# A change to a kernel

A Trainium2 kernel in Tile for eight cores. Each change is traced through the code before it is run; then its result is given, and at the end why.

## The kernel

This version passes the check below.

~~~python
from contextlib import ExitStack
import numpy as np
from concourse import bass, mybir
from concourse.masks import make_identity
BF = mybir.dt.bfloat16
F32 = mybir.dt.float32
I32 = mybir.dt.int32
ACT = mybir.ActivationFunctionType
ALU = mybir.AluOpType
AX = mybir.AxisListType
ET = mybir.EngineType
T, D = 512, 256
L = 8
N = T // L
SWEEPS = 3
S0, G0 = 1, 4
TOL = 2.0 ** -8
GROUPS = [list(range(8))]
def input_shard_spec():
    return {
        "x": (("core_a", "core_b", "hbm"), None, None),
        "cond_1024": (("core_a", "core_b", "hbm"), None),
    }
def kernel(tc, ins, outs):
    nc = tc.nc
    out = outs[0]
    x, cond = ins["x"], ins["cond_1024"]
    with ExitStack() as es:
        pool = es.enter_context(tc.sbuf_pool(name="const", bufs=1))
        sb = es.enter_context(tc.sbuf_pool(name="work", bufs=3))
        ps = es.enter_context(tc.psum_pool(name="ps", bufs=1))
        xt = pool.tile([128, 4, D], BF, name="xt")
        wx0 = pool.tile([128, 2, 1024], BF, name="wx0")
        wh0 = pool.tile([128, 2, 1024], BF, name="wh0")
        w1 = pool.tile([128, 4, 512], BF, name="w1")
        wx1 = pool.tile([128, 2, 256], BF, name="wx1")
        wh1 = pool.tile([128, 2, 256], BF, name="wh1")
        rowsA = pool.tile([128, 128], BF, name="rowsA")
        rowsB = pool.tile([128, 128], BF, name="rowsB")
        ct = pool.tile([128, 2], BF, name="ct")
        idt = pool.tile([128, 128], BF, name="idt")
        idts = pool.tile([128, 128], BF, name="idts")
        warm = pool.tile([128, 1], F32, name="warm")
        zeros = pool.tile([128, 128], BF, name="zeros")
        row = lambda a: a.rearrange("(m p) -> m p", p=128)
        nc.vector.memset(zeros[:], 0.0)
        with tc.manual_schedule(engines={ET.Pool}):
            nc.gpsimd.memset(rowsA[:], 0.0)
            nc.gpsimd.dma_start(out=rowsA[0:8, :], in_=row(ins["L0_cond_b"]))
            make_identity(nc, idt[:])
            nc.gpsimd.memset(rowsB[:], 0.0)
        with tc.manual_schedule(engines={ET.SP, ET.Activation}):
            def columns(w, n, m, e):
                cols = slice(m * 128, e * 128)
                nc.sync.dma_start(out=w[:, :, cols], in_=ins[n].rearrange("(k p) m -> p k m", p=128)[:, :, cols])
            nc.scalar.activation(warm[:], zeros[:, 0:1], ACT.Sigmoid)
            xj = x[0].rearrange("(p j) d -> p j d", j=4)
            nc.sync.dma_start(out=xt[:, 1:3], in_=xj[:, 1:3])
            columns(wx0, "L0_cond_Wx", 6, 8)
            columns(wx0, "L0_cond_Wx", 0, 2)
            columns(wx0, "L0_cond_Wx", 2, 4)
            nc.sync.dma_start(out=xt[:, 0:4:3], in_=xj[:, 0:4:3])
            columns(wx0, "L0_cond_Wx", 4, 6)
            for m in (6, 0, 2, 4):
                columns(wh0, "L0_cond_Wh", m, m + 2)
            nc.sync.dma_start(out=w1[:], in_=ins["L1_cond_w_W"].rearrange("(k p) m -> p k m", p=128))
            nc.sync.dma_start(out=wx1[:], in_=ins["L1_cond_wx_W"].rearrange("(k p) m -> p k m", p=128))
            nc.sync.dma_start(out=wh1[:], in_=ins["L1_cond_wh_W"].rearrange("(k p) m -> p k m", p=128))
        ones = pool.tile([128, 1], BF, name="ones")
        nc.gpsimd.memset(ones[:], 1.0)
        slot = lambda s: (s - S0) % L
        xT = pool.tile([128, 2, L, N], BF, name="xT")
        xW = pool.tile([128, L, 8, N], BF, name="xW")
        ind = pool.tile([128, 8, 128], BF, name="ind")
        HB, GH, CB = ([None] + [pool.tile([128, 2, N + 2], BF, name=f"{n}{p}") for p in range(1, SWEEPS + 1)]
                      for n in ("HB", "GH", "CB"))
        START, END = slice(1, N + 1), slice(2, N + 2)
        PIECES = [(0, 2), (2, 1), (3, 1), (4, 1), (5, 1), (6, 1), (7, 1)]
        Y = [pool.tile([n * N, D], BF, name=f"Y{s}") for s, n in PIECES]
        every = [pool.tile([n * N, 8, D], BF, name=f"every{s}") for s, n in PIECES]
        bA = pool.tile([128, 8], F32, name="bA")
        mx = pool.tile([1, 1], F32, name="mx")
        mxs = pool.tile([1, 8], F32, name="mxs")
        sl = lambda m: slice(m * 128, (m + 1) * 128)
        GATE = {"g": 6, "i": 0, "f": 2, "o": 4}
        def mm(dst, w, rhs):
            nc.tensor.matmul(dst, w, rhs, start=False, stop=True, skip_group_check=True)
        def inject(dst, src, w=None):
            nc.tensor.matmul(dst, idt[:] if w is None else w, src, start=True, stop=False, skip_group_check=True)
        with tc.manual_schedule(engines={ET.PE, ET.Activation, ET.DVE, ET.Pool}):
            nc.vector.tensor_copy(ind[:], idt[:, 0:8].unsqueeze(2).to_broadcast([128, 8, 128]))
            for p in range(1, SWEEPS + 1):
                nc.gpsimd.memset(CB[p][:, :, 1:2], 0.0)
            halves = lambda a: a[:].rearrange("p (c h) -> p h c", h=2)
            for h in range(2):
                nc.gpsimd.tensor_copy(halves(idts)[:, h], halves(idt)[:, 1 - h])
            ys = [pool.tile([128, 2, 2, N], BF, name=f"y{s}") for s, n in PIECES[:-1]]
            lasts = {n: pool.tile([128, 2, 2, N], BF, name=f"last_{n}") for n in ("x2", "zh", "ut")}
            for y in [*ys[1:], *lasts.values()]:
                nc.gpsimd.memset(y[:, :, 1], 0.0)
            with nc.allow_non_contiguous_dma(reason="256 values"):
                nc.gpsimd.dma_start(out=ct[:], in_=cond[0].rearrange("(k p) -> p k", p=128))
            nc.gpsimd.dma_start(out=rowsB[0:4, :], in_=row(ins["L1_cond_w_b"]))
            nc.gpsimd.dma_start(out=rowsB[4:6, :], in_=row(ins["L1_cond_wh_b"]))
            nc.gpsimd.dma_start(out=rowsB[6:8, :], in_=row(ins["L1_cond_wx_b"]))
            wt = ps.tile([128, 128], F32, name="wt", tag="o")
            for i in range(18):
                nc.tensor.matmul(wt[:], zeros[:], zeros[:], start=True, stop=True)
            tps, TURNS = {}, ((0,), (1,), (2, 3))
            def x_turn(i, tags):
                js = TURNS[i]
                if len(tags) == 1:
                    both = ps.tile([128, 2, len(js), 128], BF, name="tp", tag=tags)
                for k in range(2):
                    tps[i, k] = both[:, k] if len(tags) == 1 else ps.tile([128, len(js), 128], BF, name="tp", tag=tags[k])[:]
                    for e, j in enumerate((l + S0) % 4 for l in js):
                        nc.tensor.transpose(tps[i, k][:, e], xt[:, j, k * 128:(k + 1) * 128], (idt if j else idts)[:])
            def x_copy(eng, i, k, hss=(0, 1)):
                js = TURNS[i]
                h = slice(hss[0], hss[-1] + 1)
                dst = xT[:, k].rearrange("p (h j) c -> p h j c", j=4)[:, h, js[0]:js[-1] + 1]
                (nc.vector.tensor_copy if eng == "v" else nc.scalar.copy)(
                    dst, tps[i, k].rearrange("p j (c h) -> p h j c", h=2)[:, h])
            x_turn(0, "fo")
            x_turn(1, "zi")
            for i in range(2):
                for k in range(2):
                    x_copy("vs"[k], i, k, [0])
            for k in range(2):
                x_copy("v", 1, k, [1])
            blocks = {}
            def x_block(key, steps, ms, tag):
                blocks[key] = ps.tile([128, len(ms), len(steps), N], F32, name="pt", tag=tag), steps, ms[0]
            def x_bias(key, ms, start=True):
                pt, steps, m0 = blocks[key]
                nc.tensor.matmul(pt[:, ms[0] - m0:ms[-1] + 1 - m0], rowsA[:], ind[:, ms[0]:ms[-1] + 1, 0:len(steps) * N],
                                 start=start, stop=not start, skip_group_check=True)
            def x_part(key, ms, bias="first"):
                if bias == "first":
                    x_bias(key, ms)
                pt, steps, m0 = blocks[key]
                for k in range(2):
                    for m in ms:
                        nc.tensor.matmul(pt[:, m - m0], wx0[:, k, sl(m)], xT[:, k, steps[0]:steps[-1] + 1, :],
                                         start=(bias in ("last", "none") and k == 0 and m == ms[0]), stop=(k == 1),
                                         skip_group_check=True)
                if bias == "last":
                    x_bias(key, ms, start=False)
            def evac(eng, key, ms=None, es=None):
                pt, steps, m0 = blocks[key]
                ms, es = ms or range(m0, m0 + pt.shape[1]), es or range(len(steps))
                m, e = slice(ms[0], ms[-1] + 1), slice(es[0], es[-1] + 1)
                dst = xW[:, steps[0] + e.start:steps[0] + e.stop, m, :].rearrange("p s m c -> p m s c")
                src = pt[:, ms[0] - m0:ms[-1] + 1 - m0, e, :]
                if eng == "a":
                    for j in range(len(ms)):
                        nc.scalar.activation(dst[:, j], src[:, j], ACT.Identity, bias=bA[:, ms[j]:ms[j] + 1])
                elif eng == "b":
                    bias = bA[:, m].unsqueeze(2).unsqueeze(3).to_broadcast([128, len(ms), len(es), N])
                    nc.vector.tensor_tensor(dst, src, bias, ALU.add)
                else:
                    (nc.vector.tensor_copy if eng == "v" else nc.scalar.copy)(dst, src)
            COLS = {n: range(m, m + 2) for n, m in GATE.items()}
            IF, OG = range(0, 4), range(4, 8)
            E0, E1 = range(0, 1), range(1, 2)
            def direct(s, gates, bias="first"):
                for n in gates:
                    if (n, s) not in blocks:
                        x_block((n, s), [s], COLS[n], n)
                    x_part((n, s), COLS[n], bias)
            def beside(tick, place):
                match tick, place:
                    case 1, "o":
                        x_turn(2, "t")
                        x_part("fo1", COLS["o"], "there")
                        x_copy("s", 2, 0, [0])
                    case 1, "c":
                        x_copy("v", 2, 1, [0])
                        evac("b", "i01")
                        for n in "gifo":
                            x_block((n, 2), [2], COLS[n], n)
                            x_bias((n, 2), COLS[n])
                        direct(2, "gifo", "there")
                    case 1, "th":
                        early("o", "fo1")
                        evac("s", ("g", 2))
                        evac("s", ("i", 2))
                    case 1, "h":
                        evac("v", ("f", 2))
                        evac("v", ("o", 2))
                        evac("b", "fo1")
                    case 2, "o":
                        x_block("fo0", [0], range(2, 6), "QP")
                        x_part("fo0", range(2, 6), "none")
                    case 2, "pe":
                        direct(3, "gifo")
                        x_block("og2", [4, 5], OG, "R")
                        x_part("og2", OG, "none")
                    case 2, "so":
                        evac("s", ("g", 3))
                    case 2, "c":
                        evac("b", "fo0")
                    case 2, "th":
                        evac("s", ("i", 3))
                        evac("s", ("f", 3))
                    case 2, "h":
                        evac("v", ("o", 3))
                        evac("b", "og2", es=E0)
                        for k in range(2):
                            x_copy("v", 2, k, [1])
                    case 3, "pe":
                        x_block("if2", [4, 5], IF, "z")
                        x_part("if2", IF, "none")
                        x_block("og3", [6, 7], OG, "QP")
                        x_part("og3", OG, "none")
                    case 3, "c":
                        evac("b", "if2", es=E0)
                    case 3, "th":
                        evac("a", "og3", COLS["g"])
                    case 3, "h":
                        evac("b", "og2", es=E1)
                        evac("b", "if2", es=E1)
                    case 4, "pe":
                        x_block("if3", [6, 7], IF, "t")
                        x_part("if3", IF, "none")
                    case 4, "so":
                        evac("a", "og3", COLS["o"])
                    case 4, "u":
                        evac("b", "if3", es=E0)
                    case 5, "c":
                        evac("b", "if3", COLS["i"], E1)
                    case 6, "c":
                        evac("b", "if3", COLS["f"], E1)
                    case 5, "so":
                        for B in (*HB[1:], *GH[1:]):
                            nc.gpsimd.tensor_copy(B[:, :, 1:2], ct[:].unsqueeze(2))
            def inject_gate(n, s):
                bank = ps.tile([128, 2, N], F32, name=f"p{n}", tag=n)
                inject(bank[:], xW[:, slot(s), GATE[n]:GATE[n] + 2, :])
                return bank
            def inject_r():
                R = ps.tile([128, 2, N], F32, name="R", tag="R")
                inject(R[:], ind[:, 0:2, 0:N], rowsB[:])
                return R
            tile = lambda name: sb.tile([128, 2, N], BF, name=name)
            steps = []
            st = (None, None, None)
            for p in range(SWEEPS):
                if p > 0:
                    st = tuple(B[p][:, :, START] for B in (HB, CB, GH))
                for s in range(S0 if p == 0 else 0, L):
                    if s == L - 1:
                        new = tuple(B[p + 1][:, :, END] for B in (HB, CB, GH))
                    else:
                        new = tuple(tile(n)[:] for n in ("hn", "cn", "gn"))
                    if p == 0 and s < G0:
                        new = (new[0] if s > S0 else None, new[1], None)
                    steps.append((s, st, new, p == SWEEPS - 1, p > 0 or s >= G0))
                    st = new
            gap = {i: (B, sb.tile([128, 2, N - 1], BF, name=f"dd{i}"), sb.tile([128, 2, N - 1], BF, name=f"d2{i}"))
                   for i, B in enumerate((HB, CB, GH))}
            def gap_diff(i):
                B, dd, _ = gap[i]
                nc.vector.tensor_tensor(dd[:], B[SWEEPS - 1][:, :, 2:N + 1], B[SWEEPS][:, :, 2:N + 1], ALU.subtract)
            def gap_square(i):
                _, dd, d2 = gap[i]
                nc.vector.tensor_tensor(d2[:], dd[:], dd[:], ALU.mult)
            HELD = len(PIECES) - 3, slice(3 * N // 4, N)
            def store(eng, q, rows):
                s, n = PIECES[q]
                dst = out.rearrange("r (c s) d -> s c r d", s=L)
                for e in range(n):
                    r0, r1 = max(rows.start, e * N), min(rows.stop, (e + 1) * N)
                    eng.dma_start(out=dst[s + e, r0 - e * N:r1 - e * N], in_=every[q][r0:r1])
            def send(cc, q):
                cuts = [slice(0, N // 2), slice(N // 2, N)] if q == len(PIECES) - 1 else [slice(0, PIECES[q][1] * N)]
                incs = [cc.remote_dma_broadcast_einops(every[q][a], Y[q][a], remote_sem=cc.sems[q + i], repeat="R p d -> S p R d")
                        for i, a in enumerate(cuts)]
                for i, a in enumerate(cuts):
                    cc.wait_inc(cc.sems[q + i], incs[i], acquire=[every[q][a]])
                    if q == HELD[0]:
                        store(nc.sync, q, slice(0, HELD[1].start))
                    elif q == HELD[0] + 1:
                        store(nc.sync, q, slice(0, N // 2))
                        store(nc.sync, q, slice(N // 2, N))
                    else:
                        store(nc.sync, q, a)
            gt0 = {n: sb.tile([128, 2, 2, N], BF, name=f"s{n}01") for n in "gi"} | {n: sb.tile([128, 2, 1, N], BF, name=f"s{n}1") for n in "fo"}
            def early(n, key):
                pt, _, m0 = blocks[key]
                for j, m in enumerate(COLS[n]):
                    nc.scalar.activation(gt0[n][:, j], pt[:, m - m0], ACT.Tanh if n == "g" else ACT.Sigmoid, bias=bA[:, m:m + 1])
            x_block("g01", [0, 1], COLS["g"], "QP")
            x_block("i01", [0, 1], COLS["i"], "R")
            x_block("fo1", [1], range(2, 6), "z")
            x_part("g01", COLS["g"], "none")
            blocks["b"] = ps.tile([128, 8], F32, name="bt", tag="g")
            nc.tensor.matmul(blocks["b"][:], rowsA[:], idt[:, 0:8], start=True, stop=True)
            nc.vector.tensor_copy(bA[:], blocks["b"][:])
            for k in range(2):
                x_copy("v", 0, k, [1])
            x_part("i01", COLS["i"], "none")
            early("g", "g01")
            early("i", "i01")
            evac("b", "g01")
            x_part("fo1", COLS["f"], "none")
            early("f", "fo1")
            nt = len(steps)
            with tc.collective(replica_groups=GROUPS, shared_outs=[e[:] for e in every] + [mxs[:]], sems=len(PIECES) + 2) as cc:
                banks = x2 = pend = R = None
                copies, out_y, parts = [], [], [None, None]
                def product(dst, w, rhs):
                    for m in range(2):
                        for k in range(2):
                            mm(dst[:, m], w(k, m), rhs[:, k])
                RX, RG = (lambda k, m: w1[:, k, sl(m)]), (lambda k, m: w1[:, 2 + k, sl(m)])
                ZX, ZG = (lambda k, m: w1[:, k, sl(2 + m)]), (lambda k, m: w1[:, 2 + k, sl(2 + m)])
                QG, PX = (lambda k, m: wh1[:, k, sl(m)]), (lambda k, m: wx1[:, k, sl(m)])
                def emit_y(s):
                    q = next((i for i, (a, n) in enumerate(PIECES) if a + n - 1 == s), None)
                    if q is None:
                        return
                    n = PIECES[q][1]
                    if s == L - 2:
                        tp = [ps.tile([128, 128], BF, name=f"tpo{k}", tag="ft"[k])[:] for k in range(2)]
                    else:
                        tp_all = ps.tile([128, D], BF, name="tpo", tag="t")
                        tp = [tp_all[:, k * 128:(k + 1) * 128] for k in range(2)]
                    for k in range(2):
                        nc.tensor.transpose(tp[k], ys[q][:, k], idt[:])
                    if s == L - 2:
                        return [lambda eng, k=k: eng(Y[q][:, k * 128:(k + 1) * 128], tp[k][0:n * N]) for k in range(2)] + [lambda: send(cc, q)]
                    def copy(eng):
                        eng(Y[q][:], tp_all[0:n * N])
                        send(cc, q)
                    copies.append(copy)
                for tick in range(nt):
                    gru = tick > 0 and steps[tick - 1][4]
                    s, (h, c, _), (hn, cn, _), _, _ = steps[tick]
                    gt = {}
                    for n in "gifo":
                        beside(tick, n)
                        if h is None:
                            gt[n] = gt0[n][:, :, tick if n in "gi" else 0]
                            continue
                        product(banks[n], lambda k, m: wh0[:, k, sl(GATE[n] + m)], h)
                        gt[n] = tile(f"s{n}")[:]
                        nc.scalar.activation(gt[n], banks[n][:], ACT.Tanh if n == "g" else ACT.Sigmoid)
                    beside(tick, "pe")
                    beside(tick, "so")
                    if pend is not None:
                        pend()
                        pend = None
                    if c is None:
                        nc.vector.tensor_tensor(cn, gt["i"], gt["g"], ALU.mult)
                    else:
                        t1, t2 = tile("t1"), tile("t2")
                        nc.vector.tensor_tensor(t1[:], gt["i"], gt["g"], ALU.mult)
                        nc.vector.tensor_tensor(t2[:], gt["f"], c, ALU.mult)
                        if out_y:
                            out_y.pop()()
                        nc.vector.tensor_tensor(cn, t1[:], t2[:], ALU.add)
                    beside(tick, "c")
                    if gru:
                        s1, (_, _, g), (_, _, gn), emit, _ = steps[tick - 1]
                        if R is None:
                            R = inject_r()
                        product(R, RX, x2)
                        QP = ps.tile([128, 4, N], F32, name="QP", tag="QP")
                        if tick == nt - 1:
                            for part in parts:
                                product(R, RG, part)
                            P = ps.tile([128, 2, N], F32, name="P", tag="g")
                            inject(QP[:, 0:2], ind[:, 4:6, 0:N], rowsB[:])
                            product(QP, QG, g)
                        else:
                            P = QP[:, 2:4]
                            inject(QP[:], ind[:, 4:8, 0:N], rowsB[:])
                            product(QP[:, 2:4], PX, x2)
                            if g is not None:
                                product(R, RG, g)
                                product(QP, QG, g)
                        Z = ps.tile([128, 2, N], F32, name="Z", tag="z")
                        inject(Z[:], ind[:, 2:4, 0:N], rowsB[:])
                        product(Z, ZX, x2)
                        if g is not None:
                            product(Z, ZG, g)
                        if tick > 1 and steps[tick - 2][3]:
                            emit_y(steps[tick - 2][0])
                        if tick == nt - 1:
                            inject(P[:], ind[:, 6:8, 0:N], rowsB[:])
                            product(P, PX, x2)
                        beside(tick, "z")
                        rr = tile("rr")
                        nc.scalar.activation(rr[:], R[:], ACT.Sigmoid)
                        R = None
                    if hn is not None:
                        th = tile("th")
                        nc.scalar.activation(th[:], cn, ACT.Tanh)
                    beside(tick, "th")
                    if gru:
                        z = tile("z")
                        nc.scalar.activation(z[:], Z[:], ACT.Sigmoid)
                        while copies and tick < nt - 1:
                            copies.pop()(nc.scalar.copy)
                        rq = tile("rq")
                        nc.vector.tensor_tensor(rq[:], rr[:], QP[:, 0:2], ALU.mult)
                    def add_rq():
                        mm(P[:], idt[:], rq[:])
                    if tick + 1 < nt:
                        banks = {n: (blocks[n, tick + 1][0][:, :, 0, :] if (n, tick + 1) in blocks else None) if tick < 3 else inject_gate(n, steps[tick + 1][0]) for n in "gifo"}
                    if gru:
                        add_rq()
                        R = inject_r()
                    while copies:
                        copies.pop()(nc.vector.tensor_copy)
                    if hn is not None:
                        nc.vector.tensor_tensor(hn, gt["o"], th[:], ALU.mult)
                    if steps[tick][4] and tick < nt - 1:
                        x2n = tile("x2")
                        nc.vector.tensor_tensor(x2n[:, :], xT[:, :, slot(s), :], hn, ALU.add)
                    beside(tick, "h")
                    if gru:
                        tm = tile("tm")
                        nc.scalar.activation(tm[:], P[:], ACT.Tanh)
                        u = tile("u")
                        nc.vector.tensor_scalar(u[:], z[:], -1.0, 1.0, ALU.mult, ALU.add)
                        beside(tick, "u")
                        zh = None if g is None else tile("zh")
                        if g is not None:
                            nc.vector.tensor_tensor(zh[:], z[:], g, ALU.mult)
                        def pend(u=u, tm=tm, zh=zh, gn=gn, x2=x2, s1=s1, emit=emit):
                            if zh is None:
                                nc.vector.tensor_tensor(gn, u[:], tm[:], ALU.mult)
                                return
                            ut = tile("ut")
                            nc.vector.tensor_tensor(ut[:], u[:], tm[:], ALU.mult)
                            parts[:] = zh, ut
                            if not emit:
                                nc.vector.tensor_tensor(gn, zh[:], ut[:], ALU.add)
                                return
                            q = [i for i, (a, n) in enumerate(PIECES) if a <= s1][-1]
                            y = ys[q][:, :, s1 - PIECES[q][0]]
                            if s1 < L - 2:
                                nc.vector.tensor_tensor(gn, zh[:], ut[:], ALU.add)
                                out_y.append(lambda: nc.vector.tensor_tensor(y, x2[:, :], gn, ALU.add))
                            else:
                                xz = tile("xz")
                                nc.vector.tensor_tensor(xz[:], x2[:, :], zh[:], ALU.add)
                                nc.vector.tensor_tensor(gn, zh[:], ut[:], ALU.add)
                                nc.vector.tensor_tensor(y, xz[:], ut[:], ALU.add)
                    if steps[tick][4] and tick < nt - 1:
                        x2 = x2n
                pend()
                _, (_, _, g), (h, _, gn), _, _ = steps[-1]
                xs = xT[:, :, slot(L - 1), :]
                x2, zh, ut = (lasts[n][:, :, 0] for n in ("x2", "zh", "ut"))
                nc.vector.tensor_tensor(x2, xs, h, ALU.add)
                P, Q, Z = (ps.tile([128, 2, N], F32, name=n, tag=t) for n, t in (("P", "o"), ("Q", "QP"), ("Z", "z")))
                rr, z, rq, tm, u = (tile(n) for n in ("rr", "z", "rq", "tm", "u"))
                product(R, RX, xs)
                inject(Z[:], ind[:, 2:4, 0:N], rowsB[:])
                product(Z, ZX, xs)
                product(R, RX, h)
                inject(Q[:], ind[:, 4:6, 0:N], rowsB[:])
                product(R, RG, parts[0])
                inject(P[:], ind[:, 6:8, 0:N], rowsB[:])
                product(R, RG, parts[1])
                nc.scalar.activation(rr[:], R[:], ACT.Sigmoid)
                product(Z, ZX, h)
                product(Q, QG, g)
                halves = emit_y(L - 2)
                product(Z, ZG, g)
                halves[0](nc.scalar.copy)
                nc.scalar.activation(z[:], Z[:], ACT.Sigmoid)
                product(P, PX, xs)
                product(P, PX, h)
                gap_diff(0)
                gap_diff(1)
                nc.vector.tensor_tensor(rq[:], rr[:], Q[:], ALU.mult)
                halves[1](nc.vector.tensor_copy)
                halves[2]()
                yt = [ps.tile([128, 128], F32, name=f"yt{k}", tag="gi"[k]) for k in range(2)]
                for k in range(2):
                    nc.tensor.matmul(yt[k][:], lasts["x2"][:, k], idt[:], start=True, stop=False, skip_group_check=True)
                mm(P[:], idt[:], rq[:])
                nc.scalar.activation(tm[:], P[:], ACT.Tanh)
                nc.vector.tensor_scalar(u[:], z[:], -1.0, 1.0, ALU.mult, ALU.add)
                nc.vector.tensor_tensor(zh, z[:], g, ALU.mult)
                for k in range(2):
                    mm(yt[k][:], lasts["zh"][:, k], idt[:])
                nc.vector.tensor_tensor(ut, u[:], tm[:], ALU.mult)
                gap_square(1)
                for k in range(2):
                    mm(yt[k][:], lasts["ut"][:, k], idt[:])
                nc.vector.tensor_tensor(gn, zh, ut, ALU.add)
                gap_square(0)
                nc.vector.tensor_copy(Y[-1][:, 0:128], yt[0][0:N])
                nc.scalar.copy(Y[-1][:, 128:], yt[1][0:N])
                store(nc.scalar, *HELD)
                send(cc, len(PIECES) - 1)
                gap_diff(2)
                gap_square(2)
                sums = ps.tile([1, 3, N - 1], F32, name="sums", tag="t")
                for i in range(3):
                    for k in range(2):
                        nc.tensor.matmul(sums[:, i], ones[:], gap[i][2][:, k], start=(k == 0), stop=(k == 1), skip_group_check=True)
                nc.vector.tensor_reduce(mx[:], sums[:], AX.XY, ALU.max)
                inc = cc.remote_dma_broadcast_einops(mxs[:], mx[:], remote_sem=cc.sems[-1], repeat="R p f -> S p (R f)")
                cc.wait_inc(cc.sems[-1], inc, acquire=[mxs[:]])
            top = pool.tile([1, 1], F32, name="top")
            nc.vector.tensor_reduce(top[:], mxs[:], AX.X, ALU.max)
            v = nc.values_load(top[0:1, 0:1].bitcast(I32), min_val=0, max_val=2 ** 31 - 1)
            with tc.If(v > int(np.float32(D * TOL ** 2).view(np.int32)), preferred_fallthrough_block=False):
                xo = pool.tile([128, 2, T], BF, name="xo")
                wo = pool.tile([128, 8, T], BF, name="wo")
                yo = pool.tile([128, 2, T], BF, name="yo")
                for s in range(L):
                    nc.vector.tensor_copy(xo[:].rearrange("p k (c s) -> p s k c", s=L)[:, s], xT[:, :, slot(s)])
                    nc.vector.tensor_copy(wo[:].rearrange("p m (c s) -> p s m c", s=L)[:, s], xW[:, slot(s)])
                one = lambda name, n=2: pool.tile([128, n, 1], BF, name=name)
                h, c, g = one("h1"), one("c1"), one("g1")
                nc.vector.tensor_copy(h[:], HB[1][:, :, 1:2])
                nc.vector.tensor_copy(g[:], HB[1][:, :, 1:2])
                nc.vector.memset(c[:], 0.0)
                xi, wi, gs, gg, t1, t2, th, x2, fu, rq, tm, dl, yi = (
                    one(f"o{i}", n) for i, n in enumerate((2, 8, 6, 2, 2, 2, 2, 2, 4, 2, 2, 2, 2)))
                with tc.For_i(0, T, 1) as i:
                    nc.vector.tensor_copy(xi[:], xo[:, :, bass.ds(i, 1)])
                    nc.vector.tensor_copy(wi[:], wo[:, :, bass.ds(i, 1)])
                    A = ps.tile([128, 8, 1], F32, name="A", tag="i")
                    inject(A[:], wi[:])
                    for m in range(8):
                        for k in range(2):
                            mm(A[:, m], wh0[:, k, sl(m)], h[:, k])
                    nc.scalar.activation(gs[:], A[:, 0:6], ACT.Sigmoid)
                    nc.scalar.activation(gg[:], A[:, 6:8], ACT.Tanh)
                    nc.vector.tensor_tensor(t1[:], gs[:, 0:2], gg[:], ALU.mult)
                    nc.vector.tensor_tensor(t2[:], gs[:, 2:4], c[:], ALU.mult)
                    nc.vector.tensor_tensor(c[:], t1[:], t2[:], ALU.add)
                    nc.scalar.activation(th[:], c[:], ACT.Tanh)
                    nc.vector.tensor_tensor(h[:], gs[:, 4:6], th[:], ALU.mult)
                    nc.vector.tensor_tensor(x2[:], xi[:], h[:], ALU.add)
                    G = ps.tile([128, 8, 1], F32, name="G", tag="R")
                    inject(G[:], ind[:, :, 0:1], rowsB[:])
                    for m in range(2):
                        for k in range(2):
                            mm(G[:, 4 + m], wh1[:, k, sl(m)], g[:, k])
                            mm(G[:, 6 + m], wx1[:, k, sl(m)], x2[:, k])
                            for j in (m, 2 + m):
                                mm(G[:, j], w1[:, k, sl(j)], x2[:, k])
                                mm(G[:, j], w1[:, 2 + k, sl(j)], g[:, k])
                    nc.scalar.activation(fu[:], G[:, 0:4], ACT.Sigmoid)
                    nc.vector.tensor_tensor(rq[:], fu[:, 0:2], G[:, 4:6], ALU.mult)
                    mm(G[:, 6:8], idt[:], rq[:])
                    nc.scalar.activation(tm[:], G[:, 6:8], ACT.Tanh)
                    nc.vector.tensor_tensor(dl[:], g[:], tm[:], ALU.subtract)
                    nc.vector.tensor_tensor(dl[:], dl[:], fu[:, 2:4], ALU.mult)
                    nc.vector.tensor_tensor(g[:], tm[:], dl[:], ALU.add)
                    nc.vector.tensor_tensor(yi[:], x2[:], g[:], ALU.add)
                    nc.vector.tensor_copy(yo[:, :, bass.ds(i, 1)], yi[:])
                again = [pool.tile([128, 8, D], BF, name=f"again{j}") for j in range(4)]
                for j in range(4):
                    tp = ps.tile([128, D], BF, name="tp2", tag="t")
                    for k in range(2):
                        nc.tensor.transpose(tp[:, k * 128:(k + 1) * 128], yo[:, k, j * 128:(j + 1) * 128], idt[:])
                    nc.scalar.copy(xt[:, j], tp[:])
                with tc.collective(replica_groups=GROUPS, shared_outs=[a[:] for a in again], sems=4) as cc:
                    for j in range(4):
                        inc = cc.remote_dma_broadcast_einops(again[j][:], xt[:, j], remote_sem=cc.sems[j], repeat="R p d -> S p R d")
                        cc.wait_inc(cc.sems[j], inc, acquire=[again[j][:]])
                        nc.sync.dma_start(out=out.rearrange("r (j p) d -> j p r d", j=4)[j], in_=again[j][:])
~~~

## The check

Each version is built for the chip and then run in the instruction-level simulator with its race detector on. The run must end, and the outputs must be finite and agree with the reference within bounds. A version can fail by a data race, a semaphore race, a deadlock, NaN or inf, wrong values, a read of memory that it has not written, or a refusal by the build. The simulator fills memory that was never written with NaN and refuses most reads of bytes that still belong to an earlier tile. Tile gives a tile its slot at its first write; tiles of one tag take their slots in the order in which the code first writes them, while other ready work may be reordered; a deadlock over slots is found when the kernel is built.

## Change 1, to the kernel above

~~~diff
--- before.py
+++ after.py
@@ -35,7 +35,7 @@
         w1 = pool.tile([128, 4, 512], BF, name="w1")
         wx1 = pool.tile([128, 2, 256], BF, name="wx1")
         wh1 = pool.tile([128, 2, 256], BF, name="wh1")
-        rowsA = pool.tile([128, 128], BF, name="rowsA")
+        rowsA = pool.tile([8, 128], BF, name="rowsA")
         rowsB = pool.tile([128, 128], BF, name="rowsB")
         ct = pool.tile([128, 2], BF, name="ct")
         idt = pool.tile([128, 128], BF, name="idt")
@@ -45,14 +45,16 @@
         row = lambda a: a.rearrange("(m p) -> m p", p=128)
         nc.vector.memset(zeros[:], 0.0)
         with tc.manual_schedule(engines={ET.Pool}):
-            nc.gpsimd.memset(rowsA[:], 0.0)
-            nc.gpsimd.dma_start(out=rowsA[0:8, :], in_=row(ins["L0_cond_b"]))
             make_identity(nc, idt[:])
+            halves = lambda a: a[:].rearrange("p (c h) -> p h c", h=2)
+            for h in range(2):
+                nc.gpsimd.tensor_copy(halves(idts)[:, h], halves(idt)[:, 1 - h])
             nc.gpsimd.memset(rowsB[:], 0.0)
         with tc.manual_schedule(engines={ET.SP, ET.Activation}):
             def columns(w, n, m, e):
                 cols = slice(m * 128, e * 128)
                 nc.sync.dma_start(out=w[:, :, cols], in_=ins[n].rearrange("(k p) m -> p k m", p=128)[:, :, cols])
+            nc.scalar.dma_start(out=rowsA[:], in_=row(ins["L0_cond_b"]))
             nc.scalar.activation(warm[:], zeros[:, 0:1], ACT.Sigmoid)
             xj = x[0].rearrange("(p j) d -> p j d", j=4)
             nc.sync.dma_start(out=xt[:, 1:3], in_=xj[:, 1:3])
@@ -65,7 +67,6 @@
                 columns(wh0, "L0_cond_Wh", m, m + 2)
             nc.sync.dma_start(out=w1[:], in_=ins["L1_cond_w_W"].rearrange("(k p) m -> p k m", p=128))
             nc.sync.dma_start(out=wx1[:], in_=ins["L1_cond_wx_W"].rearrange("(k p) m -> p k m", p=128))
-            nc.sync.dma_start(out=wh1[:], in_=ins["L1_cond_wh_W"].rearrange("(k p) m -> p k m", p=128))
         ones = pool.tile([128, 1], BF, name="ones")
         nc.gpsimd.memset(ones[:], 1.0)
         slot = lambda s: (s - S0) % L
@@ -91,9 +92,6 @@
             nc.vector.tensor_copy(ind[:], idt[:, 0:8].unsqueeze(2).to_broadcast([128, 8, 128]))
             for p in range(1, SWEEPS + 1):
                 nc.gpsimd.memset(CB[p][:, :, 1:2], 0.0)
-            halves = lambda a: a[:].rearrange("p (c h) -> p h c", h=2)
-            for h in range(2):
-                nc.gpsimd.tensor_copy(halves(idts)[:, h], halves(idt)[:, 1 - h])
             ys = [pool.tile([128, 2, 2, N], BF, name=f"y{s}") for s, n in PIECES[:-1]]
             lasts = {n: pool.tile([128, 2, 2, N], BF, name=f"last_{n}") for n in ("x2", "zh", "ut")}
             for y in [*ys[1:], *lasts.values()]:
@@ -103,6 +101,7 @@
             nc.gpsimd.dma_start(out=rowsB[0:4, :], in_=row(ins["L1_cond_w_b"]))
             nc.gpsimd.dma_start(out=rowsB[4:6, :], in_=row(ins["L1_cond_wh_b"]))
             nc.gpsimd.dma_start(out=rowsB[6:8, :], in_=row(ins["L1_cond_wx_b"]))
+            nc.gpsimd.dma_start(out=wh1[:], in_=ins["L1_cond_wh_W"].rearrange("(k p) m -> p k m", p=128))
             wt = ps.tile([128, 128], F32, name="wt", tag="o")
             for i in range(18):
                 nc.tensor.matmul(wt[:], zeros[:], zeros[:], start=True, stop=True)
@@ -121,27 +120,37 @@
                 dst = xT[:, k].rearrange("p (h j) c -> p h j c", j=4)[:, h, js[0]:js[-1] + 1]
                 (nc.vector.tensor_copy if eng == "v" else nc.scalar.copy)(
                     dst, tps[i, k].rearrange("p j (c h) -> p h j c", h=2)[:, h])
+            blocks = {}
+            def x_block(key, steps, ms, tag):
+                blocks[key] = ps.tile([128, len(ms), len(steps), N], F32, name="pt", tag=tag), steps, ms[0]
+            def x_bias(key, ms, start=True):
+                pt, steps, m0 = blocks[key]
+                nc.tensor.matmul(pt[:, ms[0] - m0:ms[-1] + 1 - m0], rowsA[:], ind[0:8, ms[0]:ms[-1] + 1, 0:len(steps) * N],
+                                 start=start, stop=not start, skip_group_check=True)
+            COLS = {n: range(m, m + 2) for n, m in GATE.items()}
+            IF, OG = range(0, 4), range(4, 8)
+            E0, E1 = range(0, 1), range(1, 2)
+            x_block("g01", [0, 1], COLS["g"], "QP")
+            x_block("i01", [0, 1], COLS["i"], "R")
+            x_block("fo1", [1], range(2, 6), "t")
+            x_bias("g01", COLS["g"])
+            x_bias("fo1", range(2, 6))
             x_turn(0, "fo")
             x_turn(1, "zi")
+            x_bias("i01", COLS["i"])
             for i in range(2):
                 for k in range(2):
                     x_copy("vs"[k], i, k, [0])
             for k in range(2):
                 x_copy("v", 1, k, [1])
-            blocks = {}
-            def x_block(key, steps, ms, tag):
-                blocks[key] = ps.tile([128, len(ms), len(steps), N], F32, name="pt", tag=tag), steps, ms[0]
-            def x_bias(key, ms, start=True):
-                pt, steps, m0 = blocks[key]
-                nc.tensor.matmul(pt[:, ms[0] - m0:ms[-1] + 1 - m0], rowsA[:], ind[:, ms[0]:ms[-1] + 1, 0:len(steps) * N],
-                                 start=start, stop=not start, skip_group_check=True)
-            def x_part(key, ms, bias="first"):
+            def x_part(key, ms, bias="first", es=None):
                 if bias == "first":
                     x_bias(key, ms)
                 pt, steps, m0 = blocks[key]
+                es = es or range(len(steps))
                 for k in range(2):
                     for m in ms:
-                        nc.tensor.matmul(pt[:, m - m0], wx0[:, k, sl(m)], xT[:, k, steps[0]:steps[-1] + 1, :],
+                        nc.tensor.matmul(pt[:, m - m0, es[0]:es[-1] + 1], wx0[:, k, sl(m)], xT[:, k, steps[es[0]]:steps[es[-1]] + 1, :],
                                          start=(bias in ("last", "none") and k == 0 and m == ms[0]), stop=(k == 1),
                                          skip_group_check=True)
                 if bias == "last":
@@ -152,17 +161,11 @@
                 m, e = slice(ms[0], ms[-1] + 1), slice(es[0], es[-1] + 1)
                 dst = xW[:, steps[0] + e.start:steps[0] + e.stop, m, :].rearrange("p s m c -> p m s c")
                 src = pt[:, ms[0] - m0:ms[-1] + 1 - m0, e, :]
-                if eng == "a":
-                    for j in range(len(ms)):
-                        nc.scalar.activation(dst[:, j], src[:, j], ACT.Identity, bias=bA[:, ms[j]:ms[j] + 1])
-                elif eng == "b":
+                if eng == "b":
                     bias = bA[:, m].unsqueeze(2).unsqueeze(3).to_broadcast([128, len(ms), len(es), N])
                     nc.vector.tensor_tensor(dst, src, bias, ALU.add)
                 else:
                     (nc.vector.tensor_copy if eng == "v" else nc.scalar.copy)(dst, src)
-            COLS = {n: range(m, m + 2) for n, m in GATE.items()}
-            IF, OG = range(0, 4), range(4, 8)
-            E0, E1 = range(0, 1), range(1, 2)
             def direct(s, gates, bias="first"):
                 for n in gates:
                     if (n, s) not in blocks:
@@ -171,66 +174,69 @@
             def beside(tick, place):
                 match tick, place:
                     case 1, "o":
-                        x_turn(2, "t")
+                        x_turn(2, "z")
+                        x_copy("s", 2, 0, [0])
                         x_part("fo1", COLS["o"], "there")
-                        x_copy("s", 2, 0, [0])
+                        early("o", "fo1")
                     case 1, "c":
                         x_copy("v", 2, 1, [0])
-                        evac("b", "i01")
                         for n in "gifo":
                             x_block((n, 2), [2], COLS[n], n)
                             x_bias((n, 2), COLS[n])
                         direct(2, "gifo", "there")
                     case 1, "th":
-                        early("o", "fo1")
                         evac("s", ("g", 2))
                         evac("s", ("i", 2))
                     case 1, "h":
                         evac("v", ("f", 2))
                         evac("v", ("o", 2))
-                        evac("b", "fo1")
+                        evac("v", "i01")
                     case 2, "o":
                         x_block("fo0", [0], range(2, 6), "QP")
                         x_part("fo0", range(2, 6), "none")
                     case 2, "pe":
+                        blocks["b"] = ps.tile([128, 8], F32, name="bt", tag="g")
+                        nc.tensor.matmul(blocks["b"][:], rowsA[:], idt[0:8, 0:8], start=True, stop=True)
+                        nc.vector.tensor_copy(bA[:], blocks["b"][:])
                         direct(3, "gifo")
-                        x_block("og2", [4, 5], OG, "R")
-                        x_part("og2", OG, "none")
+                        x_block(4, [4], range(8), "R")
+                        x_part(4, range(8), "none")
                     case 2, "so":
                         evac("s", ("g", 3))
                     case 2, "c":
-                        evac("b", "fo0")
+                        evac("v", "fo1")
                     case 2, "th":
                         evac("s", ("i", 3))
                         evac("s", ("f", 3))
                     case 2, "h":
                         evac("v", ("o", 3))
-                        evac("b", "og2", es=E0)
+                        evac("b", "fo0")
+                        evac("b", 4, OG)
+                    case 3, "pe":
+                        x_block(5, [5], range(8), "QP")
+                        x_part(5, range(8), "none")
+                        x_block(6, [6], range(8), "t")
+                        x_part(6, range(8))
+                    case 3, "so":
                         for k in range(2):
-                            x_copy("v", 2, k, [1])
-                    case 3, "pe":
-                        x_block("if2", [4, 5], IF, "z")
-                        x_part("if2", IF, "none")
-                        x_block("og3", [6, 7], OG, "QP")
-                        x_part("og3", OG, "none")
+                            x_copy("s", 2, k, [1])
                     case 3, "c":
-                        evac("b", "if2", es=E0)
+                        evac("b", 4, IF)
                     case 3, "th":
-                        evac("a", "og3", COLS["g"])
+                        evac("s", 6, OG)
                     case 3, "h":
-                        evac("b", "og2", es=E1)
-                        evac("b", "if2", es=E1)
-                    case 4, "pe":
-                        x_block("if3", [6, 7], IF, "t")
-                        x_part("if3", IF, "none")
+                        evac("b", 5, OG)
+                    case 4, "c":
+                        evac("b", 5, IF)
                     case 4, "so":
-                        evac("a", "og3", COLS["o"])
-                    case 4, "u":
-                        evac("b", "if3", es=E0)
+                        evac("s", 6, IF)
+                    case 4, "z":
+                        x_block(7, [7], range(8), "t")
+                        x_part(7, range(8), "none")
                     case 5, "c":
-                        evac("b", "if3", COLS["i"], E1)
+                        evac("b", 7, OG)
                     case 6, "c":
-                        evac("b", "if3", COLS["f"], E1)
+                        evac("b", 7, IF)
                     case 5, "so":
                         for B in (*HB[1:], *GH[1:]):
                             nc.gpsimd.tensor_copy(B[:, :, 1:2], ct[:].unsqueeze(2))
@@ -288,22 +294,17 @@
             gt0 = {n: sb.tile([128, 2, 2, N], BF, name=f"s{n}01") for n in "gi"} | {n: sb.tile([128, 2, 1, N], BF, name=f"s{n}1") for n in "fo"}
             def early(n, key):
                 pt, _, m0 = blocks[key]
-                for j, m in enumerate(COLS[n]):
-                    nc.scalar.activation(gt0[n][:, j], pt[:, m - m0], ACT.Tanh if n == "g" else ACT.Sigmoid, bias=bA[:, m:m + 1])
-            x_block("g01", [0, 1], COLS["g"], "QP")
-            x_block("i01", [0, 1], COLS["i"], "R")
-            x_block("fo1", [1], range(2, 6), "z")
-            x_part("g01", COLS["g"], "none")
-            blocks["b"] = ps.tile([128, 8], F32, name="bt", tag="g")
-            nc.tensor.matmul(blocks["b"][:], rowsA[:], idt[:, 0:8], start=True, stop=True)
-            nc.vector.tensor_copy(bA[:], blocks["b"][:])
+                m = COLS[n][0] - m0
+                nc.scalar.activation(gt0[n][:], pt[:, m:m + 2], ACT.Tanh if n == "g" else ACT.Sigmoid)
+            for e in (E0, E1):
+                x_part("g01", COLS["g"], "there", e)
+            early("g", "g01")
             for k in range(2):
                 x_copy("v", 0, k, [1])
-            x_part("i01", COLS["i"], "none")
-            early("g", "g01")
+            x_part("i01", COLS["i"], "there")
             early("i", "i01")
-            evac("b", "g01")
-            x_part("fo1", COLS["f"], "none")
+            evac("v", "g01")
+            x_part("fo1", COLS["f"], "there")
             early("f", "fo1")
             nt = len(steps)
             with tc.collective(replica_groups=GROUPS, shared_outs=[e[:] for e in every] + [mxs[:]], sems=len(PIECES) + 2) as cc:
~~~

### Trace

1. The diff, hunk by hunk.
   - `rowsA` becomes [8,128]. Its memset goes, and its load moves from `nc.gpsimd` to `nc.scalar`.
   - The `idts` copies move up beside `make_identity`.
   - The `wh1` load moves from sync to gpsimd.
   - `x_block`/`x_bias` move before `x_turn`. Blocks g01 (tag QP), i01 (R) and fo1 (now t, was z) get their bias matmul first. `ind` is cut to `ind[0:8, ...]`.
   - `x_part` gains `es`. `evac` loses "a".
   - `beside` is rewritten: `x_turn(2)` moves from tag t to z, `bt` moves to tick 2, and blocks 4, 5, 6, 7 of one step each go in tags R, QP, t, t. The second-half `x_copy` of turn 2 moves from (2,"h") to (3,"so").
   - `early` reads without `bA`.

2. `rowsA` operands. `x_bias` multiplies `rowsA[:]` (8 partitions) by `ind[0:8, ...]` (8 partitions), both from partition 0. The contraction is 8 on each side. `bt` uses `idt[0:8, 0:8]`, giving [128,8]. All eight rows are written by the one DMA, so dropping the memset leaves no unwritten row. The bias dtype is not printed. The HWDGE queue cannot cast, as the Trainium skill's DMA page says; x and the weights already go from sync into BF tiles, and nothing printed shows that the bias differs.

3. `idts`, `wh1`. `idts` is written from `idt` after `make_identity`, and its first reader is the transpose with j = 0, (l+1)%4 = 0, so l = 3, in `x_turn(2)`. `wh1` is written in full before `QG` first reads it. Both are ordered by Tile's tracking.

4. Early blocks and PSUM bits. `x_bias("g01")` has start=True over the whole [128,2,2,64] output (1024 bytes), then `x_part(..., "there", e)` has start=False and adds one step at a time: `pt[:, m - m0, 0:1]` against `xT[:, k, 0:1]`, then 1:2. fo1's bias covers m 2..5 in one matmul, with f added before the loop and o at tick 1. No other `first_mm` falls in these banks meanwhile, so the sums hold. `early` shapes: g is [128,2,2,64] on both sides; for o, m = 4-2 = 2, so `pt[:, 2:4]` is [128,2,1,64]. Correct.

5. Do the tags wait in a circle? The steps begin at s=1, so tick = s-1 at first and the GRU flag is first true at tick 3 (s=4); `gru` starts at tick 4.
   - Tag t: fo1, last read (2,"c"); block 6 from (3,"pe"), last read (4,"so"); block 7 from (4,"z"), last read (6,"c").
   - Tag z: tp of turn 1, then turn 2, last read (3,"so"); `Z` at tick 4.
   - Tag QP: g01, fo0 at tick 2, block 5 at tick 3, last read (4,"c"); then `QP` of tick 4.
   - Tag R: i01, block 4 at tick 2, last read (3,"c"); then `R` at tick 4.
   - Tag g: (g,2), read by tick 2's activation, then `bt`, copied to `bA`, then (g,3).
   
   Every holder's last reader is written before the next holder's first write, so no cycle is seen.

6. `bA` now first exists at (2,"pe"). Its readers are fo0 and block 4 at (2,"h") and later blocks. g01, i01, fo1, 6 and the direct blocks carry their bias and use "v" or "s". Each block gets the bias exactly once.

7. Is every xW slot written before `inject_gate`? Tick 3 injects slot 4: OG at (2,"h"), IF at (3,"c"). Tick 4, slot 5: (3,"h") and (4,"c"). Tick 5, slot 6: (3,"th") and (4,"so"). Tick 6, slot 7: (5,"c") and (6,"c"). All stand earlier in the code.

8. Is every xT slot written before the `x_part` that reads it? `dst` is `xT[:, k]` seen as h, j, with slot = 4h + j.
   - Turn 0: h=0 gives slot 0, h=1 gives slot 4, both before the loop; the slot 4 copy comes just before i01.
   - Turn 1: slots 1 and 5, before the loop.
   - Turn 2, js = (2,3): h=0 gives slots 2 and 3 at tick 1, by `x_copy("s", 2, 0, [0])` and `x_copy("v", 2, 1, [0])`.
   - Turn 2, h=1: slots 6 and 7, written only by `x_copy("s", 2, k, [1])`, now in `case 3, "so"`.
   
   Block 4 reads slot 4, block 5 reads slot 5: written. Block 6 is formed in `case 3, "pe"`: `x_part(6, range(8))` reads `xT[:, k, 6:7, :]`.

9. Which of the two places at tick 3 comes first? The loop has `beside(tick, "pe")` and, on the following line, `beside(tick, "so")`. So block 6's sixteen matmuls are recorded before the copies into slot 6. Tile takes the dependency from the order of the code: the later copy becomes a write after a read and must wait for the matmuls. It cannot be reordered ahead of them. In the earlier version the copy stood in (2,"h"), a tick before any reader.

10. Could something else have written slot 6? `xT` comes from a bufs=1 pool, has no memset, and `x_copy` is its only writer. With hss = [0], `h = slice(0, 1)`, so tick 1's copies touch slots 2 and 3 only. Nothing fills slot 6 before tick 3. The matmuls therefore read never-written bytes on every schedule. Those are NaN in the simulator, and would pass through block 6 into xW slot 6 by `evac("s", 6, OG)`, then into tick 6's gates.

11. Block 7, at (4,"z"), reads slot 7 after (3,"so") has written it. GRU reads of `xT[:, :, slot(s), :]` for slot 6 (s=7, tick 6) also come later. Only block 6 is hit.

12. Weighing. Tags, bias sums and shapes hold as traced; the bias dtype on the scalar queue is a small open point. The certain fault is block 6 reading `xT` slot 6 at (3,"pe") before its only first writer at (3,"so"). The forecast is a failure by a read of memory never written, with NaN spreading from it as the alternative form in which it would be reported.

Verdict before the run: it reads memory that it has not written, or goes out of bounds (chance of passing: 3 in 100).

### Result

The version read memory that it had not written, or went out of bounds.

~~~text
concourse.bass_interp.WorkerFailure: Worker process crashed during simulation: 1 (exit code 1), 2 (exit code 1), 3 (exit code 1), 4 (exit code 1), 5 (exit code 1), 6 (exit code 1), 7 (exit code 1), 8 (exit code 1)
Worker 1 raised RuntimeError: Attempt to read data for sbuf tensor xT_146 (id: 20) accessed memory that's uninitialized
(The other workers' errors are in this exception's `raised`, and on stderr.)
~~~

## Trying a fix

Steps 8 to 10 found this fault: the message's uninitialized `xT_146` is `xT`, whose slot 6 `x_part(6, range(8))` reads at (3,"pe") before the copies at (3,"so"). The ids 146 and 20 name the tensor, not a slot. The copies must precede block 6.

~~~diff
--- before.py
+++ after.py
@@ -216,9 +216,8 @@
                         x_block(5, [5], range(8), "QP")
                         x_part(5, range(8), "none")
+                        for k in range(2):
+                            x_copy("s", 2, k, [1])
                         x_block(6, [6], range(8), "t")
                         x_part(6, range(8))
-                    case 3, "so":
-                        for k in range(2):
-                            x_copy("s", 2, k, [1])
                     case 3, "c":
                         evac("b", 4, IF)
~~~

Both `x_copy` calls now precede block 6, so slots 6 and 7 are written before blocks 6 and 7 read them. The copies read the tag z tile of tick 1, and `Z` first comes at tick 4. The scalar engine depends only on earlier work, so no circle arises. The tags, bias sums and xW slots recount correctly; a hidden race or wrong value remains a small risk. Chance of passing: 90 in 100.

The patched version passed the check.

The pass confirms that, with turn 2's second-half copies ahead of block 6, no other fault stops the check; the patched version was not run on a chip. The patch cures the fault, since slot 6 now has its producer first. It gives up only the `case 3, "so"` place, and the rest of the change stays. Placing the copies in `case 2, "h"`, as in the kernel before the change, would also put them first, untested here.

## Why change 1 failed

Under Tile, outside a `For_i` body, a read depends only on writes that stand earlier in the code; a write recorded later has to wait for the read and can never supply it. That rule comes from Tile's tracking of accesses in program order, and the simulator's refusal agrees with it. Before the change the copies stood in (2,"h"), and the first reader of slots 6 and 7 was `og3` at (3,"pe").

A chip would be harmed too (not run): the matmuls would multiply leftover SBUF bytes, and `evac` would carry them into `xW` slot 6.

The trace in hindsight. The forecast was right. Steps 8 to 10 decided it, and their account of block 6's sixteen matmuls recounts as 8 values of m times 2 of k. Step 12 left the bias dtype on the scalar queue open; the failing version already got through the build with that load, and the patched version keeps it and passes. The alternative of step 12, NaN spreading, did not come about: the simulator stopped at the read.

To carry over. When a change moves a copy or its consumers to another place or another tick, list for each slot the writer and the first reader in the order in which the loop calls those places: under Tile, outside a `For_i` body, a reader written first makes the later copy wait for it, and never the reverse.
